# A change to a kernel

A Trainium2 kernel in raw Bass. Each change is traced through the code before it is run; then its result is given, and at the end why.

## The inputs

From the reference program:

~~~python
kernel_name = 'mk_adaln_d1_jaxref_r8_2682d9'
_drawn_inputs = setup_inputs
def setup_inputs(seed: int=0):
    np.random.seed(seed)
    _w = jnp.asarray
    def _L0_attn_setup():
        import jax, jax.numpy as jnp
        import numpy as np
        DIM_IN, DIM_K, DIM_V, NH = (128, 128, 128, 16)
        DK, DV = (DIM_K // NH, DIM_V // NH)
        key = jax.random.key(seed)
        kx, kq, kk, kv = jax.random.split(key, 4)
        x = jax.random.normal(kx, (4, 256, DIM_IN), dtype=jnp.float32)
        Wq = jax.random.normal(kq, (DIM_K, DIM_IN), dtype=jnp.float32) / np.sqrt(DIM_IN)
        Wk = jax.random.normal(kk, (DK, DIM_IN), dtype=jnp.float32) / np.sqrt(DIM_IN)
        Wv = jax.random.normal(kv, (DV, DIM_IN), dtype=jnp.float32) / np.sqrt(DIM_IN)
        return {'x': x, 'Wq': Wq, 'Wk': Wk, 'Wv': Wv}
    _L0_attn_in = _L0_attn_setup()
    def _L0_ffn_setup():
        import jax, jax.numpy as jnp
        import numpy as np
        TOP_K = 2
        key = jax.random.key(seed)
        ks = jax.random.split(key, 6)
        B, T, H, E, F = (2, 256, 128, 8, 512)
        s = 0.02
        return {'hidden_states': jax.random.normal(ks[0], (B, T, H), dtype=jnp.float32), 'router_w': jax.random.normal(ks[1], (E, H), dtype=jnp.float32) * s, 'w1': jax.random.normal(ks[2], (E, F, H), dtype=jnp.float32) * s, 'b1': jax.random.normal(ks[3], (E, F), dtype=jnp.float32) * s, 'w2': jax.random.normal(ks[4], (E, H, F), dtype=jnp.float32) * s, 'b2': jax.random.normal(ks[5], (E, H), dtype=jnp.float32) * s}
    _L0_ffn_in = _L0_ffn_setup()
    _L0_c = _w((lambda *s: np.random.randn(*s).astype(np.float32) * 0.05)(8, 128))
    _L0_wmod = _w((lambda *s: np.random.randn(*s).astype(np.float32) * 0.05)(128, 6 * 128) * 128 ** (-0.5))
    _d = {'L0_attn_x': _L0_attn_in['x'], 'L0_attn_Wq': _L0_attn_in['Wq'], 'L0_attn_Wk': _L0_attn_in['Wk'], 'L0_attn_Wv': _L0_attn_in['Wv'], 'L0_ffn_router_w': _L0_ffn_in['router_w'], 'L0_ffn_w1': _L0_ffn_in['w1'], 'L0_ffn_b1': _L0_ffn_in['b1'], 'L0_ffn_w2': _L0_ffn_in['w2'], 'L0_ffn_b2': _L0_ffn_in['b2'], 'L0_c': _L0_c, 'L0_wmod': _L0_wmod}
    _x0 = _d['L0_attn_x']
    _d['L0_attn_x'] = jax.random.normal(jax.random.fold_in(jax.random.key(seed), 1), (8, 512, 128), dtype=_x0.dtype)
    del _x0
    return _d
def setup_inputs(seed=0):
    import zlib
    import numpy as np
    out = dict(_drawn_inputs(seed))
    spreads = {}
    factors = {'L0_ffn_router_w': 6.366,
     'L0_ffn_w1': 6.052,
     'L0_ffn_b1': 8.0,
     'L0_ffn_w2': 5.951,
     'L0_ffn_b2': 8.0}
    for name, (base, spread) in spreads.items():
        noise = np.random.default_rng([zlib.crc32(name.encode()), seed]).standard_normal(out[name].shape)
        drawn = base * np.exp(spread * noise) if base else spread * noise
        out[name] = jnp.asarray(drawn.astype(out[name].dtype))
    for name, factor in factors.items():
        out[name] = (out[name] * factor).astype(out[name].dtype)
    return out
~~~

## The kernel

This version passes the check below. Parts that the changes do not touch are left out, as marked.

~~~python
import math
import concourse.bass as bass
from concourse import mybir
from contextlib import ExitStack
FP32 = mybir.dt.float32
BF16 = mybir.dt.bfloat16
I32 = mybir.dt.int32
ALU = mybir.AluOpType
ACT = mybir.ActivationFunctionType
AX = mybir.AxisListType
B, S, D = 8, 512, 128
NH, DK = 16, 8
T = S // 128
NT = B * T
E, F = 8, 512
FC = F // 128
TS = 128
CHUNK = (6, 2)
TILES = [(2 * n * S + E * (TS - 1)) // TS for n in CHUNK]
NTILES = sum(TILES)
CAP = [n * S + TS for n in CHUNK]
ROW = D + 2
G = 4
NG = NH // G
SCALE = DK ** -0.5
EPS = 1e-5
QUAD = 32
CONSTS = 4 * 128 + E + NT
# ... lines 29 to 43 stand in the diff
    def link(self, ins):
        ins.then_inc(self.sem, 1)
        self.at = self.at + 1
        self.eng.wait_ge(self.sem, START + self.at)
        if self.passed:
            self.eng.sem_inc(self.passed, 1)
# ... lines 50 to 54 left out
def pipeline(eng, count, stages, depth=2, lead=True):
# ... lines 56 to 69 left out
def adaln_block(nc, x, wq_t, wk_t, wv_t, router_t, w1_t, b1_t, w2_t, b2, c_t, wmod, constants, shift_rows, fill_rows, out):
# ... lines 71 to 77 left out
    with ctx:
        def sb(name, shape, dt=FP32):
            return ctx.enter_context(nc.sbuf_tensor(name, shape, dt))
        semaphores = {name: ctx.enter_context(nc.semaphore(name)) for name in (SEMAPHORES + FROM_ZERO).split()}
        sem = semaphores.get
        X = sb("X", [128, NT, D])
        consts = sb("consts", [128, CONSTS])
        ident, before, ones = (consts[:, 128 * n:128 * (n + 1)] for n in range(3))
# ... lines 86 to 99 left out
        mod_row = sb("mod_row", [128, B, 4, D])
        GA, SB, CB, GB = range(4)
        eps = sb("eps", [128, 1])
        zero = sb("zero", [128, 1])
        ps = ctx.enter_context(nc.psum_tensor("ps", [128, 8 * 512], FP32))
        def bank(n, count=1):
            return ps[:, 512 * n:512 * (n + count)]
        Q = [sb(f"Q{p}", [128, NH, S], BF16) for p in (0, 1)]
        K = [sb(f"K{p}", [128, 2, S], BF16) for p in (0, 1)]
# ... lines 109 to 118 left out
        col_done, row_done, row_out = sem("col_done"), sem("row_done"), sem("row_out")
# ... lines 120 to 122 left out
        def load_operands(eng, b, p, loaded, begin=0, end=3):
# ... lines 124 to 176 left out
        diag = sb("diag", [D, B, 4, D])
# ... lines 178 to 242 left out
        SETS = 4
        parts = [sb(f"parts{n}", [D, 2, 3, S], BF16) for n in range(SETS)]
# ... lines 245 to 267 left out
                    def normalize(b, k):
                        p = k % 2
                        eng.wait_ge(xT_done, START + b - 1)
                        for t in range(T):
                            eng.tensor_scalar(xn[p][:, t, :], one(X, b * T + t), ln_mean[:, bass.ds(b * T + t, 1)],
                                              ln_rstd[:, bass.ds(b * T + t, 1)], ALU.subtract, ALU.mult).then_inc(xn_done, 1)
# ... lines 274 to 374 left out
        att = [sb(f"att{p}", [128, T, D]) for p in (0, 1)]
        P = [sb(f"P{p}", [128, G, S]) for p in (0, 1)]
        neg_max = [sb(f"neg_max{p}", [128, G * T]) for p in (0, 1)]
        neg_max_T = [sb(f"neg_max_T{p}", [G * T, 128]) for p in (0, 1)]
# ... lines 379 to 385 stand in the diff
            flat = flat if flat.dtype == FP32 else flat.bitcast(FP32)
            part = flat[:, at:at + math.prod(shape)]
            if len(shape) == 2:
                part = part.rearrange("p (a b) -> p a b", a=shape[0])
            if len(shape) == 3:
                part = part.rearrange("p (a b c) -> p a b c", a=shape[0], b=shape[1])
            return part
        in_diag, in_parts, in_Q = "d b k e -> d (b k e)", "d i k s -> d (i k s)", "p h s -> p (h s)"
# ... lines 394 to 399 stand in the diff
        chosen = [sb(f"chosen{p}", [128, T, E]) for p in (0, 1)]
        best = [sb(f"best{p}", [128, 2, T]) for p in (0, 1)]
        second = [sb(f"second{p}", [128, T]) for p in (0, 1)]
# ... lines 403 to 414 left out
        passed_e = sb("passed_e", [128, max(TILES), E])
        expert_f, tile_of = sb("expert_f", [128, max(TILES)]), sb("tile_of", [128, max(TILES)])
        tile_expert = sb("tile_expert", [1, NTILES], I32)
# ... lines 418 to 446 stand in the diff
        scattered = [sem(f"scattered{p}") for p in range(YD)]
        to_set, w_copied, xsT_done, xsT_out, up_done, gelu_done, down_done, y_out, share_done, weight_own = (
            sem(n) for n in ("to_set", "w_copied", "xsT_done", "xsT_out", "up_done", "gelu_done", "down_done", "y_out", "share_done",
                             "weight_own"))
        first_done, mix_own, sum_done = sem("first_done"), sem("mix_own"), sem("sum_done")
        y_loaded = [sem(f"y_loaded{p}") for p in range(CD)]
        out_stored = [sem(f"out_stored{p}") for p in range(CD)]
        LAST = B - 1
# ... lines 455 to 458 left out
        def tokens_of(b):
            return slice(b * T, (b + 1) * T)
        def chunk_of(b):
            return 0 if b < CHUNK[0] else 1
        def batch_at(g, n):
            b = (g - n) // NG - 1
            return b if (g - n) % NG == 0 and 0 <= b < B else None
        def ring_order():
            units = [("maximum", 0, n // G, n % G) for n in range(G * T)] + [("maxima turned", 0)]
            units += [("maximum", 1, n // G, n % G) for n in range(G * T)]
            for g in range(GROUPS):
                for s in range(T):
                    for j in range(G):
                        if g + 2 < GROUPS:
# ... lines 473 to 497 stand in the diff
            if unit in USED_AT:
                eng.wait_ge(ring_used, START + USED_AT[unit] + 1)
            else:
                eng.wait_ge(ring_copied, START + COPIED_AT[unit] + 1)
        def wait_free(eng, *unit):
            if unit in LATE_UNITS:
                n = LATE_UNITS.index(unit)
                if n:
                    wait_taken(eng, *LATE_UNITS[n - 1])
            elif RING_AT[unit] >= RING:
                wait_taken(eng, *UNITS[RING_AT[unit] - RING])
        def wait_full(eng, *unit):
            eng.wait_ge(ring_full, START + RING_AT[unit] + 1)
# ... lines 511 to 517 stand in the diff
            these = tokens_of(b)
            even, odd, tmp = ln_stats[:, these, 1], ln_stats[:, these, 4], newton[:, these]
            own = Chain(eng, var2_done, b * VAR_OPS)
# ... lines 521 to 586 left out
        def slots(eng, b):
            p, c = b % 2, chunk_of(b)
            n = (b - c * CHUNK[0]) * T
            own = Chain(eng, slot_own, slot_ops(b))
            wait_taken(eng, "ranks", b)
            for t in range(T):
                own.link(eng.tensor_tensor(runs[c][:, n + t + 1, :], runs[c][:, n + t, :], rk[p][:, 1, t, :], ALU.add))
            own.link(eng.tensor_tensor(slot_of[:], rk[p][:, 0, :, :], runs[c][:, n:n + T, :], ALU.add))
            own.link(eng.tensor_tensor(slot_in[:], hot[p][:], slot_of[:, None, :, :].to_broadcast([128, 2, T, E]), ALU.mult))
            over_last(own, b, slot_f[:], slot_in[:], ALU.add, four[:], two[:])
            own.link(eng.tensor_copy(slot[p][:], slot_f[:]))
        def route(eng, b, t):
            p = b % 2
            eng.wait_ge(slot_own, START + slot_ops(b + 1))
            for k in range(2):
                eng.indirect_dma_start(h_sorted[chunk_of(b)], bass.IndirectOffsetOnAxis(ap=slot[p][:, k, t:t + 1], axis=0),
                                       hs[p][:, t, :], None).then_inc(routed[p], 16)
# ... lines 604 to 640 left out
        with nc.Block() as block:
            @block.sync
            def _(eng):
                def shift(g):
                    eng.wait_ge(max_split, START + (g + 1) * 4)
# ... lines 646 to 651 stand in the diff
                        at = eng.value_load(fill_at[0:1, c, e:e + 1], min_val=0, max_val=E * CAP[c] - TS)
# ... lines 653 to 660 stand in the diff
                            eng.wait_ge(routed[p], (CHUNK[0] + c * CHUNK[1]) // 2 * (2 * T * 16))
                    if t >= XD:
                        eng.wait_ge(to_set, START + t - XD + 1)
                    at = eng.value_load(tile_row[0:1, t:t + 1], min_val=0, max_val=E * CAP[c] + (E - 1) * TS)
                    eng.dma_start(xs[t % XD][:], h_sorted[c][bass.ds(at, TS), :]).then_inc(tile_loaded[t % XD], 16)
                def load_y(b):
                    if b in (0, CHUNK[0]):
                        for p in range(YD):
                            eng.wait_ge(scattered[p], 16 * tiles_at(p, YD, TILES[0] if b == 0 else NTILES))
                    if b >= CD:
                        eng.wait_ge(mix_own, START + (b - CD + 1) * MIX_OPS)
# ... lines 672 to 683 stand in the diff
                    b = g // NG + 1
                    refill = g % NG == 0 and 2 <= b < B
# ... lines 686 to 697 stand in the diff
                        store(STORE_AT[t])
                stores_left = [b for b in range(CHUNK[0]) if TILES[0] + 14 + 3 * b >= NTILES]
                loads_left = [b for b in range(CHUNK[0]) if not any(b in of for t, of in LOAD_Y_AT.items() if t < NTILES)]
# ... lines 701 to 710 left out
            def _(eng):
                def maximum(g, s, j):
                    if g % NG == 0 and s == 0 and j == 0:
                        eng.wait_ge(batch_loaded[buffer_of(g)], START + (g // NG // 2 + 1) * (16 * LOADS))
                    unit = ("maximum", g, s, j)
                    wait_free(eng, *unit)
                    for q in range(128 // QUAD):
                        at = 128 * s + QUAD * q
# ... lines 719 to 725 left out
                def scores(g, s, u):
# ... lines 727 to 731 left out
                    for j in range(2):
                        for q in range(128 // QUAD):
                            at = 128 * s + QUAD * q
                            ins = eng.matmul(bank(2 * u + j)[QUAD * q:QUAD * (q + 1), :], K[p][:, 1, at:at + QUAD],
                                             Q[p][:, g % NG * G + 2 * u + j, :], start=True, stop=True, tile_position=(0, QUAD * q))
                    ins.then_inc(score_done, 1)
                def values(g, s):
                    if s == 0 and g > 0:
                        eng.wait_ge(att_out, START + g)
                    eng.wait_ge(exp_done, START + (g * T + s) * 2 + 2)
                    for j in range(G):
# ... lines 743 to 754 stand in the diff
                        eng.wait_ge(row_out, START + b - 3)
                    eng.matmul(bank(b % 4), ones, diag[:, b, :, :].rearrange("p k d -> p (k d)"), start=True, stop=True).then_inc(row_done, 1)
                def turn_batch(b):
                    eng.wait_ge(rows_own, START + (b + 1) * ROWS_OPS)
                    wait_free(eng, "rows turned", b)
                    for t in range(T):
                        ins = eng.transpose(ring_bank("rows turned", b)[:, 128 * t:128 * (t + 1)], hs[b % 2][:, t, 0:D], ident)
                    ins.then_inc(ring_full, 1)
                def logits(b):
                    wait_taken(eng, "rows turned", b)
                    wait_free(eng, "logits", b)
                    for t in range(T):
                        ins = eng.matmul(ring_bank("logits", b)[:, E * t:E * (t + 1)], hT2[:, 128 * t:128 * (t + 1)], rw[:, 0:E],
                                         start=True, stop=True)
                    ins.then_inc(ring_full, 1)
                def ranks(b):
                    eng.wait_ge(top_own, START + b * TOP_OPS + TOP_OPS - 1)
                    wait_free(eng, "ranks", b)
                    flat = chosen[b % 2][:].rearrange("p t e -> p (t e)")
                    eng.matmul(ring_bank("ranks", b)[:, 0:T * E], before, flat, start=True, stop=True)
                    eng.matmul(ring_bank("ranks", b)[:, T * E:2 * T * E], ones, flat, start=True, stop=True).then_inc(ring_full, 1)
# ... lines 776 to 789 left out
                def down(t):
# ... lines 791 to 794 left out
                    for c in range(FC):
                        ins = eng.matmul(bank(DOWN_BANK[t % 2])[:, 0:D], hid[t % HD][:, c, :], W2[:, bass.ds(e, 1), c, :].rearrange("p a d -> p (a d)"),
# ... lines 797 to 807 left out
                for g in range(GROUPS):
                    for s in range(T):
                        for j in range(G):
                            if g + 2 < GROUPS:
# ... lines 812 to 863 stand in the diff
                        eng.wait_ge(pv_done, START + g * T + s - 1)
                    eng.wait_ge(score_done, START + (g * T + s) * 2 + u + 1)
                    nc.scalar.activation(P[s % 2][:, 2 * u:2 * u + 2, :], bank(2 * u, 2).rearrange("p (j t) -> p j t", j=2),
                                         ACT.Exp, bias=zero[:], scale=SCALE).then_inc(exp_done, 1)
                def normalize_rows(b, tokens):
                    eng.wait_ge(rstd2_own, START + (b + 1) * NEWTON_OPS)
                    if b >= 2:
                        eng.wait_ge(rows_own, START + (b - 1) * ROWS_OPS)
                    for t in tokens:
# ... lines 873 to 878 stand in the diff
                def logits_out(b):
                    wait_full(eng, "logits", b)
                    nc.scalar.copy(lg[b % 2][:].rearrange("p t e -> p (t e)"), ring_bank("logits", b)[:, 0:T * E]).then_inc(ring_copied, 1)
                def ranks_out(b):
                    wait_full(eng, "ranks", b)
                    if b >= 2:
                        eng.wait_ge(slot_own, START + slot_ops(b - 1))
                    nc.scalar.copy(rk[b % 2][:].rearrange("p a t e -> p (a t e)"), ring_bank("ranks", b)[:, 0:2 * T * E]).then_inc(ring_copied, 1)
# ... lines 887 to 893 left out
                def first_rows(b):
                    eng.wait_ge(weight_own, START + 3)
                    eng.wait_ge(y_loaded[b % CD], START + (b // CD + 1) * 16)
                    if b >= CD:
                        eng.wait_ge(mix_own, START + (b - CD + 1) * MIX_OPS)
                    for t in range(T):
# ... lines 900 to 939 stand in the diff
                        nc.scalar.preload_act_table(ACT.Gelu)
                    if t in COMBINE_AT:
                        first_rows(COMBINE_AT[t])
                for b in range(CHUNK[0], B):
                    first_rows(b)
            @block.vector
            def _(eng):
                def take_maximum(g, s, j):
# ... lines 948 to 969 stand in the diff
                        eng.bn_stats(ln_stats[:, b * T + t, :], X[:, b * T + t, :]).then_inc(stat_own, 1)
                def weights(t):
                    e = eng.value_load(tile_expert[0:1, t:t + 1], min_val=0, max_val=E - 1)
                    if t >= HD:
# ... lines 974 to 977 left out
                def transposed(t):
# ... lines 979 to 984 left out
                    row = xs[t % XD]
                    eng.scalar_tensor_tensor(to_now[t % XD][:], row[:, D + 1:D + 2], own_expert[:, t:t + 1], row[:, D:D + 1],
                                             ALU.not_equal, ALU.add).then_inc(to_set, 1)
                def results(t):
# ... lines 989 to 995 stand in the diff
                    own.link(eng.reciprocal(weight[:, :, 0], share_den[:]))
# ... lines 997 to 1025 stand in the diff
                                top_two(Chain(eng, top_own, b * TOP_OPS + k), b, k)
# ... lines 1027 to 1034 stand in the diff
                eng.wait_ge(experts_loaded, START + 4 * 16)
                eng.wait_ge(meta_own, START + META_OPS)
                for t in range(AHEAD):
# ... lines 1038 to 1044 stand in the diff
                    if t + AHEAD == TILES[0]:
                        eng.wait_ge(meta_own, START + 2 * META_OPS)
# ... lines 1047 to 1068 stand in the diff
                for b in range(CHUNK[0], B):
                    mix(b)
            @block.gpsimd
            def _(eng):
                def split(g):
# ... lines 1074 to 1077 left out
                    eng.sem_inc(passed, 1)
                    split_in_three(own, neg_max_T[g % 2][:], max_rest[g % 2][:], [max_parts[g % 2][:, part, :] for part in range(3)])
                def scatter(t):
# ... lines 1081 to 1091 stand in the diff
                eng.memset(minus_half[:], -0.5).then_inc(begun, 1)
                eng.wait_ge(row_out, START + B)
                eng.wait_ge(begun, START + 3)
                for g in range(GROUPS):
# ... lines 1096 to 1109 left out
                    if batch_at(g, 2) is not None:
                        rows(eng, batch_at(g, 2))
                    if batch_at(g, 6) is not None:
# ... lines 1113 to 1125 stand in the diff
                    if b >= CHUNK[0] or TILES[0] + 7 + 3 * b >= NTILES:
                        sum_rows(b)
def kernel(L0_attn_x, L0_attn_Wq, L0_attn_Wk, L0_attn_Wv, L0_ffn_router_w, L0_ffn_w1, L0_ffn_b1, L0_ffn_w2, L0_ffn_b2,
# ... lines 1129 to 1170 left out
~~~

## The check

Each version is built for the chip and then run in the instruction-level simulator with its race detector on. The run must end, and the outputs must be finite and agree with the reference within bounds. A version can fail by a data race, a semaphore race, a deadlock, NaN or inf, wrong values, a read of memory that it has not written, or a refusal by the build. The simulator fills memory that was never written with NaN and refuses most reads of bytes that still belong to an earlier tile. The race detector takes semaphore waits and drains, with what follows from them, as order. Queue order serves between TensorE's matmuls and transposes, except in the row-tile case below; on another engine it does not order a compute instruction's write after an earlier compute instruction's read, whatever the distance. It also counts as data races, when nothing orders them, two engines on one PSUM bank and 32-partition quadrant, reads included; two matmuls from different row tiles of one tiling mode into one bank and quadrant; and two Pool instructions in which different Q7 cores both read or both write the same 16 partitions, the cores being counted from each operand's start partition. A wait on an engine's compute instruction covers its earlier compute instructions. Most reads of SBUF or PSUM bytes last written under another tensor's name are refused, padding included.

## Change 1, to the kernel above

~~~diff
--- before.py
+++ after.py
@@ -29,15 +29,15 @@
 START = 64
 SEMAPHORES = """
     xn_done xT_done hT_done proj_done hi_done rest_done mid_done lo_done v_set v_copied ring_full ring_used ring_copied
-    score_done exp_done pv_done att_out recip_done xn2_done rows_own top_own slot_own meta_own begun to_set share_done
+    score_done exp_done pv_done att_out xn2_done rows_own top_own slot_own meta_own begun to_set share_done
     w_copied xsT_done xsT_out up_done gelu_done down_done y_out weight_own x_arrived0 x_arrived1 x_arrived2 x_arrived3
-    batch_loaded0 batch_loaded1 stored0 stored1 stored2 stored3 shift_loaded0 shift_loaded1 spare_filled filled
+    batch_loaded0 batch_loaded1 stored0 stored1 stored2 stored3 shift_loaded0 shift_loaded1 regrouped0 regrouped1 spare_filled filled
     tile_loaded0 tile_loaded1 tile_loaded2 tile_loaded3 tile_loaded4 tile_loaded5 tile_loaded6 tile_loaded7
     y_loaded0 y_loaded1 y_loaded2 y_loaded3 out_stored0 out_stored1 out_stored2 out_stored3 c_loaded loaded experts_loaded passed
     dve_own silu_exp silu_done mod_own diag_done mod_out col_done row_done row_out const_set op_set rows_loaded
     stat_own var_done std_done var2_done rstd2_own max_split x1_own first_done mix_own sum_done
 """
-FROM_ZERO = "routed0 routed1 scattered0 scattered1 scattered2 scattered3"
+FROM_ZERO = "routed0 routed1 scattered0 scattered1 scattered2 scattered3 scattered4 scattered5 scattered6 scattered7"
 class Chain:
     def __init__(self, eng, sem, at=0, passed=None):
         self.eng, self.sem, self.at, self.passed = eng, sem, at, passed
@@ -379,7 +379,8 @@
         max_rest = [sb(f"max_rest{p}", [G * T, 128]) for p in (0, 1)]
         max_parts = [sb(f"max_parts{p}", [G * T, 3, 128], BF16) for p in (0, 1)]
         att_u = [sb(f"att_u{p}", [128, S]) for p in (0, 1)]
-        recip = [sb(f"recip{p}", [128, T, G]) for p in (0, 1)]
+        recip = [sb(f"recip{p}", [128, T, NH]) for p in (0, 1)]
+        sums_T = [sb(f"sums_T{p}", [NH, S]) for p in (0, 1)]
         gated = sb("gated", [128, T, D])
         def carved(tensor, order, at, *shape):
             flat = tensor[:].rearrange(order)
@@ -394,6 +395,7 @@
         xn2 = [carved(diag, in_diag, 512 * p, T, D) for p in (0, 1)]
         hT2 = carved(diag, in_diag, 1024, S)
         hs = [carved(diag, in_diag, 1536 + T * ROW * p, T, ROW) for p in (0, 1)]
+        heads_T = [carved(diag, in_diag, 1536 + 2 * T * ROW + S * p, S) for p in (0, 1)]
         lg = [sb(f"lg{p}", [128, T, E]) for p in (0, 1)]
         rk = [sb(f"rk{p}", [128, 2, T, E]) for p in (0, 1)]
         hot = [sb(f"hot{p}", [128, 2, T, E]) for p in (0, 1)]
@@ -418,29 +420,31 @@
         tile_row = sb("tile_row", [1, NTILES], I32)
         fill_at = sb("fill_at", [1, 2, E], I32)
         own_expert = sb("own_expert", [128, NTILES])
-        XD, YD, HD, UD = 8, 4, 4, 3
+        XD, YD, HD, UD = 8, 8, 4, 3
         xs = [sb(f"xs{p}", [128, ROW]) for p in range(XD)]
         to_now = [sb(f"to_now{p}", [128, 1], I32) for p in range(XD)]
         w1_now = [carved(parts[p], in_parts, 0, F + FC + D) for p in range(HD)]
         hid = [carved(parts[p], in_parts, 644, FC, TS) for p in range(HD)]
         xsT = [carved(parts[p], in_parts, 1156, TS) for p in range(HD)]
-        ys = [carved(parts[p], in_parts, 1284, D) for p in range(YD)]
+        ys = [sb(f"ys{p}", [128, D]) for p in range(YD)]
         CD = 4
         y = [carved(Q[p // 2], in_Q, 2048 * (p % 2), T, 2, D) for p in range(CD)]
         first = [carved(Q[p // 2], in_Q, 2048 * (p % 2) + 1024, T, D) for p in range(CD)]
         res = [carved(Q[p // 2], in_Q, 2048 * (p % 2) + 1536, T, D) for p in range(CD)]
         RING = 3
+        REGROUPS = (G + 1) * 16
         GROUPS = B * NG
-        X1_OPS, VAR_OPS, NEWTON_OPS, ROWS_OPS, TOP_OPS, META_OPS, MIX_OPS = 2, 8, 6, 3, 13, 18, T + 1
+        X1_OPS, VAR_OPS, NEWTON_OPS, ROWS_OPS, TOP_OPS, META_OPS, MIX_OPS = 3, 8, 6, 3, 13, 18, 2 * T
         ON_DVE = (B - 2, B - 1)
         def slot_ops(end):
             return sum(7 + (1 if b in ON_DVE else 3) for b in range(end))
-        ring_full, ring_used, ring_copied, score_done, exp_done, pv_done, att_out, recip_done = (
-            sem(n) for n in ("ring_full", "ring_used", "ring_copied", "score_done", "exp_done", "pv_done", "att_out", "recip_done"))
+        ring_full, ring_used, ring_copied, score_done, exp_done, pv_done, att_out = (
+            sem(n) for n in ("ring_full", "ring_used", "ring_copied", "score_done", "exp_done", "pv_done", "att_out"))
         max_split, x1_own, var2_done, rstd2_own, xn2_done, rows_own, top_own, slot_own, meta_own, begun = (
             sem(n) for n in ("max_split", "x1_own", "var2_done", "rstd2_own", "xn2_done", "rows_own", "top_own", "slot_own",
                              "meta_own", "begun"))
         shift_loaded = [sem(f"shift_loaded{p}") for p in (0, 1)]
+        regrouped = [sem(f"regrouped{p}") for p in (0, 1)]
         routed = [sem(f"routed{p}") for p in (0, 1)]
         spare_filled, filled = sem("spare_filled"), sem("filled")
         tile_loaded = [sem(f"tile_loaded{p}") for p in range(XD)]
@@ -473,25 +477,26 @@
                             units.append(("maximum", g + 2, s, j))
                         if s == 0 and j == 1 and g + 1 < GROUPS:
                             units.append(("maxima turned", g + 1))
-                        if s == 2 and j == 1 and g > 0:
-                            units.append(("sums turned", g - 1))
+                        if s == 2 and j == 1 and batch_at(g, 0) is not None:
+                            units.append(("sums turned", batch_at(g, 0)))
+                        if s == 2 and j == 3 and batch_at(g, 0) is not None:
+                            units.append(("heads turned", batch_at(g, 0)))
+                        if s == 3 and j == 3 and batch_at(g, 2) is not None:
+                            units.append(("rows turned", batch_at(g, 2)))
+                        if s == 1 and j == 3 and batch_at(g, 3) is not None:
+                            units.append(("logits", batch_at(g, 3)))
                         if s == 1 and j == 3 and batch_at(g, 4) is not None:
                             units.append(("ranks", batch_at(g, 4)))
-                        if s == 3 and j == 3 and batch_at(g, 2) is not None:
-                            units.append(("rows turned", batch_at(g, 2)))
-                        if s == 1 and j == 1 and batch_at(g, 3) is not None:
-                            units.append(("logits", batch_at(g, 3)))
-            return units + [("sums turned", GROUPS - 1)]
-        COPIED = ("rows turned", "logits", "ranks")
+            return units
+        COPIED = ("maxima turned", "heads turned", "rows turned", "logits", "ranks")
         UNITS = ring_order()
-        LATE_UNITS = [("ranks", LAST - 1), ("rows turned", LAST), ("logits", LAST), ("ranks", LAST)]
+        LATE_UNITS = [("ranks", LAST - 1), ("sums turned", LAST), ("heads turned", LAST), ("rows turned", LAST), ("logits", LAST), ("ranks", LAST)]
         RING_AT = {unit: n for n, unit in enumerate(UNITS + LATE_UNITS)}
-        USED_AT = {unit: n for n, unit in enumerate(u for u in UNITS if u[0] not in COPIED)}
+        USED_AT = {unit: n for n, unit in enumerate(u for u in UNITS + LATE_UNITS if u[0] not in COPIED)}
         COPIED_AT = {unit: n for n, unit in enumerate(u for u in UNITS + LATE_UNITS if u[0] in COPIED)}
         LATE_BANK = 3
-        LAST_BANK = 4 + RING_AT["sums turned", GROUPS - 1] % RING
-        TURN_BANK = [n for n in (4, 5, 6) if n != LAST_BANK]
-        DOWN_BANK = [LAST_BANK, 7]
+        TURN_BANK = [4, 5]
+        DOWN_BANK = [6, 7]
         def ring_bank(*unit):
             return bank(LATE_BANK) if unit in LATE_UNITS else bank(4 + RING_AT[unit] % RING)
         def wait_taken(eng, *unit):
@@ -511,7 +516,10 @@
         def add_attention(eng, b):
             own = Chain(eng, x1_own, b * X1_OPS)
             x1, ga = X[:, tokens_of(b), :], mod_row[:, b, None, GA, :].to_broadcast([128, T, D])
-            wait_taken(eng, "sums turned", b * NG + NG - 1)
+            wait_taken(eng, "heads turned", b)
+            wait_taken(eng, "sums turned", b)
+            by_head = att[b % 2][:].rearrange("p t (h d) -> p t h d", h=NH)
+            own.link(eng.tensor_tensor(by_head, by_head, recip[b % 2][:, :, :, None].to_broadcast([128, T, NH, DK]), ALU.mult))
             own.link(eng.tensor_tensor(gated[:], att[b % 2][:], ga, ALU.mult))
             own.link(eng.tensor_tensor(x1, x1, gated[:], ALU.add))
         def variance(eng, b):
@@ -646,6 +654,15 @@
                     for blk in range(3):
                         at = QUAD * blk + 24
                         eng.dma_start(Q[buffer_of(g)][at:at + 1, heads_of(g), :], max_parts[g % 2][:, blk, :]).then_inc(shift_loaded[g % 2], 16)
+                def regroup(g):
+                    b, m = g // NG, g % NG
+                    eng.wait_ge(att_out, START + g + 1)
+                    if m == 0 and b >= 2:
+                        wait_full(eng, "heads turned", b - 2)
+                    for j in range(G):
+                        at = (m * G + j) * DK
+                        eng.dma_start(heads_T[b % 2][at:at + DK, :], att_u[g % 2][QUAD * j:QUAD * j + DK, :]).then_inc(regrouped[g % 2], 16)
+                    eng.dma_start(sums_T[b % 2][m * G:(m + 1) * G, :], att_u[g % 2][DK:128:QUAD, :]).then_inc(regrouped[g % 2], 16)
                 def fill(c):
                     eng.wait_ge(meta_own, START + (c + 1) * META_OPS)
                     for e in range(E):
@@ -653,8 +670,9 @@
                         eng.dma_start(h_sorted[c][bass.ds(at, TS), :], fill_rows[TS * e:TS * (e + 1), :]).then_inc(filled, 16)
                 def load_tile(t):
                     c = 0 if t < TILES[0] else 1
+                    if t == TILES[0]:
+                        fill(1)
                     if t == c * TILES[0]:
-                        fill(c)
                         eng.wait_ge(filled, START + (c + 1) * E * 16)
                         eng.wait_ge(spare_filled, START + 32)
                         for p in (0, 1):
@@ -672,12 +690,13 @@
                     eng.dma_start(y[b % CD], y_rows[b * 2 * S:(b + 1) * 2 * S, :].rearrange("(t p n) d -> p t n d", p=128, n=2)
                                   ).then_inc(y_loaded[b % CD], 16)
                 def store(b):
-                    eng.wait_ge(sum_done, START + b + 1)
+                    eng.wait_ge(sum_done, START + (b + 1) * T)
                     eng.dma_start(out_rows[b * S:(b + 1) * S, :].rearrange("(t p) d -> p t d", p=128), res[b % CD]).then_inc(out_stored[b % CD], 16)
                 shift(0)
                 for k in range(SETS):
                     eng.wait_ge(stored[k], START + B // SETS * STORES)
                 load_operands(eng, 1, 1, batch_loaded, 0, 3)
+                eng.wait_ge(row_out, START + B)
                 for c in range(2):
                     eng.dma_start(h_sorted[c][E * CAP[c]:, :], fill_rows[E * TS:, :]).then_inc(spare_filled, 16)
                 for g in range(GROUPS):
@@ -686,12 +705,18 @@
                     if refill:
                         eng.wait_ge(pv_done, START + g * T)
                         load_operands(eng, b, b % 2, batch_loaded, 0, 1)
+                    if g > 0 and g + 1 < GROUPS:
+                        regroup(g - 1)
                     if g + 1 < GROUPS:
                         shift(g + 1)
                     if refill:
                         load_operands(eng, b, b % 2, batch_loaded, 1, 3)
+                fill(0)
+                regroup(GROUPS - 2)
                 for t in range(NTILES):
                     load_tile(t)
+                    if t == 1:
+                        regroup(GROUPS - 1)
                     for b in LOAD_Y_AT.get(t, ()):
                         load_y(b)
                     if t in STORE_AT:
@@ -743,12 +768,19 @@
                         ins = eng.matmul(bank(7)[QUAD * j:QUAD * (j + 1), :], V[buffer_of(g)][:, s, :], P[s % 2][:, j, :],
                                          start=(s == 0), stop=(s == T - 1), tile_position=(0, QUAD * j))
                     ins.then_inc(pv_done, 1)
-                def back(g):
-                    eng.wait_ge(att_out, START + g + 1)
-                    wait_free(eng, "sums turned", g)
+                def turn_sums(b):
+                    for p in (0, 1):
+                        eng.wait_ge(regrouped[p], START + (b + 1) * (NG // 2) * REGROUPS)
+                    wait_free(eng, "sums turned", b)
                     for t in range(T):
-                        ins = eng.transpose(ring_bank("sums turned", g)[:, 128 * t:128 * (t + 1)],
-                                            att_u[g % 2][:, 128 * t:128 * (t + 1)], ident)
+                        ins = eng.transpose(ring_bank("sums turned", b)[:, NH * t:NH * (t + 1)],
+                                            sums_T[b % 2][:, 128 * t:128 * (t + 1)], ident[0:NH, 0:NH])
+                    ins.then_inc(ring_full, 1)
+                def turn_heads(b):
+                    wait_free(eng, "heads turned", b)
+                    for t in range(T):
+                        ins = eng.transpose(ring_bank("heads turned", b)[:, 128 * t:128 * (t + 1)],
+                                            heads_T[b % 2][:, 128 * t:128 * (t + 1)], ident)
                     ins.then_inc(ring_full, 1)
                 def modulation_row(b):
                     if b >= 4:
@@ -812,52 +844,58 @@
                                 maximum(g + 2, s, j)
                             if j % 2 == 0:
                                 scores(g, s, j // 2)
+                            if s == 2 and j == 1 and batch_at(g, 0) is not None:
+                                turn_sums(batch_at(g, 0))
+                            if s == 2 and j == 3 and batch_at(g, 0) is not None:
+                                turn_heads(batch_at(g, 0))
+                            if s == 3 and j == 3 and batch_at(g, 2) is not None:
+                                turn_batch(batch_at(g, 2))
+                            if s == 1 and j == 3 and batch_at(g, 3) is not None:
+                                logits(batch_at(g, 3))
+                            if s == 1 and j == 3 and batch_at(g, 4) is not None:
+                                ranks(batch_at(g, 4))
                             if s > 0 and j == G - 1:
                                 values(g, s - 1)
                             if s == 0 and j == 1 and g > 0:
                                 values(g - 1, T - 1)
                             if s == 0 and j == 1 and g + 1 < GROUPS:
                                 turn_maxima(g + 1)
-                            if s == 2 and j == 1 and g > 0:
-                                back(g - 1)
-                            if s == 1 and j == 3 and batch_at(g, 4) is not None:
-                                ranks(batch_at(g, 4))
-                            if s == 3 and j == 3 and batch_at(g, 2) is not None:
-                                turn_batch(batch_at(g, 2))
-                            if s == 1 and j == 1 and batch_at(g, 3) is not None:
-                                logits(batch_at(g, 3))
                 values(GROUPS - 1, T - 1)
                 eng.wait_ge(experts_loaded, START + 4 * 16)
-                eng.wait_ge(ring_used, START + len(USED_AT) - 1)
-                eng.wait_ge(ring_copied, START + len(COPIED_AT) - len(LATE_UNITS))
+                eng.wait_ge(ring_used, START + USED_AT["sums turned", LAST])
+                eng.wait_ge(ring_copied, START + COPIED_AT["ranks", LAST - 1])
                 eng.wait_ge(meta_own, START + META_OPS)
                 turn_rows(0)
                 turn_rows(1)
                 up(0)
-                back(GROUPS - 1)
-                wait_taken(eng, "sums turned", GROUPS - 1)
                 for t in range(NTILES):
                     if t + 2 < NTILES:
                         turn_rows(t + 2)
                     if t + 1 < NTILES:
                         up(t + 1)
+                    if t == 0:
+                        eng.wait_ge(att_out, START + GROUPS)
                     if t == TILES[0]:
                         eng.wait_ge(meta_own, START + 2 * META_OPS)
                     down(t)
-                    if t == 0:
+                    if t == 1:
                         ranks(LAST - 1)
-                    if t == 8:
+                    if t == 3:
+                        turn_sums(LAST)
+                    if t == 5:
+                        turn_heads(LAST)
+                    if t == 15:
                         turn_batch(LAST)
-                    if t == 10:
+                    if t == 18:
                         logits(LAST)
-                    if t == 14:
+                    if t == 24:
                         ranks(LAST)
             @block.scalar
             def _(eng):
                 def out_of_bank(g):
                     eng.wait_ge(pv_done, START + (g + 1) * T)
                     if g >= 2:
-                        wait_taken(eng, "sums turned", g - 2)
+                        eng.wait_ge(regrouped[g % 2], START + g // 2 * REGROUPS)
                     nc.scalar.copy(att_u[g % 2][:], bank(7)).then_inc(att_out, 1)
                 def exponentials(g, s, u):
                     if u == 0 and g * T + s >= 2:
@@ -873,6 +911,16 @@
                         n = b * T + t
                         nc.scalar.activation(xn2[b % 2][:, t, :], X[:, n, :], ACT.Identity, bias=shift2[:, n:n + 1],
                                              scale=rstd2[:, n:n + 1]).then_inc(xn2_done, 1)
+                def maxima_out(g):
+                    wait_full(eng, "maxima turned", g)
+                    if g >= 2:
+                        eng.wait_ge(max_split, START + (g - 1) * 4)
+                    nc.scalar.copy(neg_max_T[g % 2][:], ring_bank("maxima turned", g)[0:G * T, 0:128]).then_inc(ring_copied, 1)
+                def heads_out(b):
+                    wait_full(eng, "heads turned", b)
+                    if b >= 2:
+                        eng.wait_ge(x1_own, START + (b - 1) * X1_OPS)
+                    nc.scalar.copy(att[b % 2][:].rearrange("p t d -> p (t d)"), ring_bank("heads turned", b)).then_inc(ring_copied, 1)
                 def turned(b):
                     wait_full(eng, "rows turned", b)
                     nc.scalar.copy(hT2, ring_bank("rows turned", b)).then_inc(ring_copied, 1)
@@ -900,40 +948,47 @@
                         nc.scalar.activation(first[b % CD][:, t, :], y[b % CD][:, t, 0, :], ACT.Copy,
                                              scale=weight[:, b * T + t, 0:1]).then_inc(first_done, 1)
                 nc.scalar.preload_act_table(ACT.Exp)
+                maxima_out(0)
                 for b in range(B):
                     eng.wait_ge(row_done, START + b + 1)
                     nc.scalar.copy(mod_row[:, b, :, :].rearrange("p k d -> p (k d)"), bank(b % 4)).then_inc(row_out, 1)
                 for g in range(GROUPS):
                     for s in range(T):
                         for u in range(2):
+                            if s == 3 and u == 0 and batch_at(g, 0) is not None:
+                                heads_out(batch_at(g, 0))
+                            if s == 0 and u == 0 and batch_at(g, 3) is not None:
+                                turned(batch_at(g, 3))
+                            if s == 2 and u == 0 and batch_at(g, 3) is not None:
+                                logits_out(batch_at(g, 3))
+                            if s == 2 and u == 0 and batch_at(g, 4) is not None:
+                                ranks_out(batch_at(g, 4))
                             exponentials(g, s, u)
                             if s == 0 and u == 0 and g > 0:
                                 out_of_bank(g - 1)
+                            if s == 0 and u == 0 and g + 1 < GROUPS:
+                                maxima_out(g + 1)
                             if s == 0 and u == 1 and batch_at(g, 2) is not None:
                                 normalize_rows(batch_at(g, 2), (0, 1))
                             if s == 1 and u == 0 and batch_at(g, 2) is not None:
                                 normalize_rows(batch_at(g, 2), (2, 3))
-                            if s == 0 and u == 0 and batch_at(g, 3) is not None:
-                                turned(batch_at(g, 3))
-                            if s == 1 and u == 1 and batch_at(g, 3) is not None:
-                                logits_out(batch_at(g, 3))
-                            if s == 2 and u == 0 and batch_at(g, 4) is not None:
-                                ranks_out(batch_at(g, 4))
                 out_of_bank(GROUPS - 1)
                 nc.scalar.preload_act_table(ACT.Gelu)
                 for t in range(NTILES):
                     gelu(t)
-                    if t == 1:
+                    if t == 2:
                         ranks_out(LAST - 1)
-                    if t == 7:
+                    if t == 6:
+                        heads_out(LAST)
+                    if t == 11:
                         normalize_rows(LAST, range(T))
-                    if t == 9:
+                    if t == 16:
                         turned(LAST)
-                    if t == 11:
+                    if t == 19:
                         logits_out(LAST)
-                    if t == 15:
+                    if t == 25:
                         ranks_out(LAST)
-                    if t == 20:
+                    if t == 30:
                         nc.scalar.preload_act_table(ACT.Exp)
                         eng.wait_ge(top_own, START + B * TOP_OPS)
                         nc.scalar.activation(share[:], gap[:], ACT.Exp, bias=zero[:]).then_inc(share_done, 1)
@@ -948,22 +1003,12 @@
                     wait_full(eng, "maximum", g, s, j)
                     eng.tensor_reduce(neg_max[g % 2][:, j * T + s:j * T + s + 1], ring_bank("maximum", g, s, j), AX.X, ALU.max,
                                       negate=True).then_inc(ring_used, 1)
-                def take_turned(g):
-                    wait_full(eng, "maxima turned", g)
-                    if g >= 2:
-                        eng.wait_ge(max_split, START + (g - 1) * 4)
-                    eng.tensor_copy(neg_max_T[g % 2][:], ring_bank("maxima turned", g)[0:G * T, 0:128]).then_inc(ring_used, 1)
-                def normalize(g):
-                    b = g // NG
-                    sums = ring_bank("sums turned", g).rearrange("p (t j c) -> p t j c", t=T, j=G)
-                    wait_full(eng, "sums turned", g)
-                    eng.reciprocal(recip[g % 2][:], sums[:, :, :, DK]).then_inc(recip_done, 1)
-                    eng.wait_ge(recip_done, START + g + 1)
-                    if g % NG == 0 and b >= 2:
+                def take_sums(b):
+                    wait_full(eng, "sums turned", b)
+                    if b >= 2:
                         eng.wait_ge(x1_own, START + (b - 1) * X1_OPS)
-                    at = g % NG * G * DK
-                    eng.tensor_tensor(att[b % 2][:, :, at:at + G * DK].rearrange("p t (j d) -> p t j d", j=G), sums[:, :, :, 0:DK],
-                                      recip[g % 2][:, :, :, None].to_broadcast([128, T, G, DK]), ALU.mult).then_inc(ring_used, 1)
+                    sums = ring_bank("sums turned", b)[:, 0:T * NH].rearrange("p (t h) -> p t h", t=T)
+                    eng.reciprocal(recip[b % 2][:], sums).then_inc(ring_used, 1)
                 def stats(b):
                     eng.wait_ge(x1_own, START + (b + 1) * X1_OPS)
                     for t in range(T):
@@ -989,7 +1034,7 @@
                     if t >= YD:
                         eng.wait_ge(scattered[t % YD], 16 * (t // YD))
                     eng.wait_ge(down_done, START + t + 1)
-                    eng.tensor_tensor(ys[t % YD], bank(DOWN_BANK[t % 2])[:, 0:D], w1_now[t % HD][:, F + FC:], ALU.add).then_inc(y_out, 1)
+                    eng.tensor_tensor(ys[t % YD][:], bank(DOWN_BANK[t % 2])[:, 0:D], w1_now[t % HD][:, F + FC:], ALU.add).then_inc(y_out, 1)
                 def weigh(own):
                     eng.wait_ge(share_done, START + 1)
                     own.link(eng.tensor_scalar(share_den[:], share[:], 1.0, None, ALU.add))
@@ -997,29 +1042,28 @@
                     own.link(eng.tensor_tensor(weight[:, :, 1], weight[:, :, 0], share[:], ALU.mult))
                 def mix(b):
                     p = b % CD
-                    eng.wait_ge(first_done, START + (b + 1) * T)
                     if b >= CD:
                         eng.wait_ge(out_stored[p], START + b // CD * 16)
                     for t in range(T):
+                        eng.wait_ge(first_done, START + b * T + t + 1)
                         eng.scalar_tensor_tensor(res[p][:, t, :], y[p][:, t, 1, :], weight[:, b * T + t, 1:2],
                                                  first[p][:, t, :], ALU.mult, ALU.add).then_inc(mix_own, 1)
-                    eng.wait_ge(mix_own, START + b * MIX_OPS + T)
-                    eng.tensor_tensor(res[p], res[p], mod_row[:, b, None, GB, :].to_broadcast([128, T, D]), ALU.mult).then_inc(mix_own, 1)
+                    for t in range(T):
+                        eng.wait_ge(mix_own, START + b * MIX_OPS + t + 1)
+                        eng.tensor_tensor(res[p][:, t, :], res[p][:, t, :], mod_row[:, b, GB, :], ALU.mult).then_inc(mix_own, 1)
                 for g in (0, 1):
                     for n in range(G * T):
                         take_maximum(g, n // G, n % G)
-                    if g == 0:
-                        take_turned(0)
                 for g in range(GROUPS):
+                    if g == GROUPS - 2:
+                        number_tiles(eng, 0)
                     for s in range(T):
                         for j in range(G):
                             if g + 2 < GROUPS:
                                 take_maximum(g + 2, s, j)
-                            if s == 0 and j == 1 and g + 1 < GROUPS:
-                                take_turned(g + 1)
-                            if s == 2 and j == 1 and g > 0:
-                                normalize(g - 1)
-                            if s == 0 and j == 3 and batch_at(g, 1) is not None:
+                            if s == 2 and j == 1 and batch_at(g, 0) is not None:
+                                take_sums(batch_at(g, 0))
+                            if s == 1 and j == 3 and batch_at(g, 1) is not None:
                                 stats(batch_at(g, 1))
                             if s >= 2 and batch_at(g, 3) is not None:
                                 b, k = batch_at(g, 3), 4 * (s - 2) + j
@@ -1027,8 +1071,6 @@
                             if 4 * s + j < 5 and batch_at(g, 4) is not None:
                                 b, k = batch_at(g, 4), 8 + 4 * s + j
                                 top_two(Chain(eng, top_own, b * TOP_OPS + k), b, k)
-                    if g == GROUPS - 2:
-                        number_tiles(eng, 0)
                 own = Chain(eng, top_own, (LAST - 1) * TOP_OPS + 8)
                 for k in range(8, TOP_OPS):
                     top_two(own, LAST - 1, k)
@@ -1038,7 +1080,6 @@
                     weights(t)
                 transposed(0)
                 transposed(1)
-                normalize(GROUPS - 1)
                 for t in range(NTILES):
                     if t + 2 < NTILES:
                         transposed(t + 2)
@@ -1047,22 +1088,25 @@
                     if t + AHEAD < NTILES:
                         weights(t + AHEAD)
                     results(t)
-                    if t == 1:
+                    if t == 3:
+                        slots(eng, LAST - 1)
+                    if t == 4:
+                        take_sums(LAST)
+                    if t == 7:
                         add_attention(eng, LAST)
-                    if t == 2:
-                        slots(eng, LAST - 1)
+                    if t == 8:
                         stats(LAST)
-                    if t == 8:
+                    if t == 12:
                         rows(eng, LAST)
-                    if t == 12:
+                    if t == 21:
                         own = Chain(eng, top_own, LAST * TOP_OPS)
                         for k in range(TOP_OPS):
                             top_two(own, LAST, k)
-                    if t == 16:
+                    if t == 27:
                         slots(eng, LAST)
-                    if t == 18:
+                    if t == 30:
                         number_tiles(eng, 1)
-                    if t == 22:
+                    if t == 33:
                         weigh(Chain(eng, weight_own))
                     if t in COMBINE_AT:
                         mix(COMBINE_AT[t])
@@ -1081,11 +1125,16 @@
                     eng.wait_ge(to_set, START + t + 1)
                     eng.wait_ge(y_out, START + t + 1)
                     eng.indirect_dma_start(y_rows, bass.IndirectOffsetOnAxis(ap=to_now[t % XD][:], axis=0),
-                                           ys[t % YD], None).then_inc(scattered[t % YD], 16)
+                                           ys[t % YD][:], None).then_inc(scattered[t % YD], 16)
                 def sum_rows(b):
                     p = b % CD
-                    eng.wait_ge(mix_own, START + (b + 1) * MIX_OPS)
-                    eng.tensor_tensor(res[p], res[p], X[:, tokens_of(b), :], ALU.add).then_inc(sum_done, 1)
+                    if b < CHUNK[0]:
+                        eng.wait_ge(mix_own, START + (b + 1) * MIX_OPS)
+                        eng.tensor_tensor(res[p], res[p], X[:, tokens_of(b), :], ALU.add).then_inc(sum_done, T)
+                    else:
+                        for t in range(T):
+                            eng.wait_ge(mix_own, START + b * MIX_OPS + T + t + 1)
+                            eng.tensor_tensor(res[p][:, t, :], res[p][:, t, :], X[:, b * T + t, :], ALU.add).then_inc(sum_done, 1)
                 split(0)
                 for c in range(2):
                     eng.tensor_scalar(runs[c][:, 0, :], to_end, float(CAP[c]), float(E * CAP[c]), ALU.mult, ALU.add).then_inc(begun, 1)
@@ -1113,13 +1162,13 @@
                         route(eng, batch_at(g, 6), 3)
                 for t in range(NTILES):
                     scatter(t)
-                    if t == 2:
+                    if 4 <= t < 4 + T:
+                        route(eng, LAST - 1, t - 4)
+                    if t == 9:
                         variance(eng, LAST)
                         newton_root(eng, LAST)
-                    if 3 <= t < 3 + T:
-                        route(eng, LAST - 1, t - 3)
-                    if 17 <= t < 17 + T:
-                        route(eng, LAST, t - 17)
+                    if 28 <= t < 28 + T:
+                        route(eng, LAST, t - 28)
                     if t - 1 in COMBINE_AT:
                         sum_rows(COMBINE_AT[t - 1])
                 for b in range(B):
~~~

### Trace

1. Hunks in order.
- Semaphores: `recip_done` goes; `regrouped0/1` and `scattered4..7` come.
- Buffers: `recip` is [128,4,16], `sums_T` [16,512] is new, `heads_T` is carved from `diag`, and `ys` gets 8 own tensors.
- Constants: X1_OPS 3, MIX_OPS 8, REGROUPS 80, YD 8.
- Ring: "sums turned" is per batch, "heads turned" is new, "maxima turned" moves to the copied class. There are six late units, TURN_BANK is [4,5], DOWN_BANK [6,7].
- `add_attention`: one more multiply.
- Sync: `regroup`, an earlier `fill(0)`, a `row_out` wait.
- TensorE: `turn_sums`, `turn_heads`, reordered calls.
- ScalarE: `maxima_out`, `heads_out`, new places.
- VectorE: `take_sums`, an earlier `number_tiles`, a per-row `mix`, new tail slots.
- Pool: `sum_rows` adds T or 1; routes move.

2. Ring order against the three engines. GROUPS=32. `batch_at(g,0)` gives g=4..28 and b=0..6. Offset 2 gives g=6..30, offset 3 gives 7..31, offset 4 gives 8..28 with b=0..5. So ranks(6) and all of batch 7 except its maxima are late. For g=8 the list runs: maxima turned 9 at s0j1, ranks 0 at s1j3, sums turned 1 at s2j1, heads turned 1 at s2j3. TensorE issues the same order. ScalarE copies maxima 9 at s0, ranks at s2u0, heads at s3u0. "rows turned" closes g≡2 and is copied at the next g, s0u0, before `maxima_out(g+1)`. Logits sit at g≡3 s1j3, copied at s2u0. VectorE consumes maxima and sums in order. Counts and indices agree.

3. Late units. TensorE runs ranks6 at t=1, sums7 at 3, heads7 at 5, rows7 at 15, logits7 at 18, ranks7 at 24. ScalarE copies at 2, 6, 16, 19, 25; VectorE takes sums at 4. Is any wait circular? turn_heads(7) needs sums taken, done after results(4), which needs down(4), issued at TensorE t=4. `add_attention(7)` at t=7 needs heads_out at ScalarE t=6. Newton is at Pool t=9, normalize at ScalarE t=11, rows at VectorE t=12, turn_batch at TensorE t=15. Each is later than its producer.

4. Does losing `take_turned` on VectorE expose `neg_max`? `take_maximum(g+2,...)` starts with `wait_full(eng, "maximum", g, s, j)`. Turned(g) precedes maximum(g+2,0,0) in TensorE order and raises `ring_full` first, so the wait covers that read. For `neg_max_T`, `maxima_out` waits `max_split >= START+(g-1)*4`, which is split(g-2) finished.

5. `regroup`. It waits `att_out >= START+g+1`. Four head copies and one row copy give 80, equal to REGROUPS. out_of_bank(2) wants `regrouped[0] >= START+80`, regroup(0). out_of_bank(17) wants 8*80 on parity 1, groups 1..15. out_of_bank(31) wants 15*80, through regroup(29). Can a later regroup fill an earlier count? regroup(g+2) waits for out_of_bank(g+2), which itself waited for regroup(g) in full, so each parity has one set in flight.

6. Sync's blocking order. turn_sums(b) at g=4b+4, s2j1 needs regroup(g-1), issued in sync's same g after `pv_done START+g*T`; that count is met at TensorE s0j1. shift(g+1) follows and is needed only at the next g. For batch 7, regroup(30) precedes the tile loop and regroup(31) follows load_tile(1). load_tile(0) needs routes of batches 0..5, issued without help from tile work. TensorE asks for 16*80 on each parity at t=3, so no cycle forms.

7. Bytes of `heads_T`: it starts at 1536+1040=2576 and ends at 3600, under 4096, and hs ends at 2576, so nothing overlaps. The earlier readers of `diag` are the modulation matmuls; sync's new `eng.wait_ge(row_out, START + B)` covers them. Rows (4m+j)*8 fill all 128 partitions. Reuse for b>=2 waits "heads turned" b-2, which also covers the earlier sums turn.

8. Values. Row 32j+8 is the sum, and slice 8:128:32 gives rows 8, 40, 72, 104, four of them. The stride is in dim 0, where a DMA takes its partition. `sums_T` row 4m+j is head h. The transpose of [16,128] with `ident[0:NH,0:NH]` gives 16 columns per t, and the reciprocal reads (t h). The heads transpose gives columns h*8+d, matching `by_head`. The 4-dim broadcast has the form that `slots` already gives Pool. Pool reads no PSUM here.

9. `add_attention` order. It waits for heads and sums taken. `heads_out` and `take_sums` both wait `x1_own` at (b-1)*3 before reuse. Each link waits for its own increment, so the in-place product is finished before `gated`.

10. `maxima_out(0)` now precedes the eight row copies. modulation_row(4) waits for a row copy. If TensorE issued the modulation rows before turn_maxima(0) this would be a hang. The deciding lines, 797 to 807, are left out. If maximum(1,...) comes before the modulation rows, the new position is required, since the ring would otherwise stay full.

11. PSUM. Before tiles, TensorE waits `ring_used >= START+USED_AT["sums turned",LAST]` and `ring_copied >= START+COPIED_AT["ranks",LAST-1]`, every normal unit. Bank 7 is freed by `att_out START+GROUPS` before down(0), hence before down(1). The late bank 3 was read by exponentials covered by values(31,3). Late units hand it over one by one through `wait_free`.

12. `ys` with YD=8: results(8) waits scattered[0] >= 16, scatter(0). results(77) waits scattered[5] >= 144, nine scatters. What of `to_now`, also 8 deep? transposed(t) overwrites the indices of scatter(t-8). With YD=4 the older results waits covered it; now results(t-3) covers only t-11. Any direct wait would be in lines 979 to 984, left out, so this remains a possible race.

13. `mix`: T products, then T scalings, 8 increments. Row t waits b*8+t+1. sum_rows(6) waits 48+4+t+1. For b<6 a single Pool instruction adds 4 to `sum_done`, and store waits (b+1)*4. The Trainium skill says compute semaphores increment by 1, so an increment of 4 carries some risk of refusal; as arithmetic it matches.

14. Early `number_tiles(eng, 0)` at g=30 needs slots of batch 5, whose ranks were turned at g=28. VectorE has already taken group 31's maxima and done stats(6), so Pool needs nothing from it. fill(0) waits `meta_own`. Added SBUF is about 8.5 KiB; the total cannot be formed from the printed lines.

15. Weighing. The printed dependencies, counts and values agree. The open places are TensorE's opening order, the hidden wait for `to_now`, the increment of 4, and the SBUF total. None is shown to fail. The riskiest new access is the DMA into `heads_T` over `diag`, closed by `eng.wait_ge(row_out, START + B)` and by `wait_full(eng, "heads turned", b - 2)`. The forecast is a pass, with a data race on `to_now` and a hang at the opening as the main doubts.

Verdict before the run: it passes the check (chance of passing: 70 in 100).

### Result

The version passed the check. It also gave the right result on a Trainium2 chip.

## Why change 1 passed

A near version failed with a data race:

~~~text
PsumBankConflict: PSUM bank conflict (core 0): PE WRITE(ps) and the earlier DVE READ(ps) both use PSUM bank 5, partitions 0-31, and nothing orders them: the earlier instruction is DVE instruction #226 and engine PE is only synchronized with DVE instructions through #224.
Prior Instruction I-14092 : DVE Reciprocal wait:S[ring_full]>=177 out=[dt.float32@recip0_set:[[64, 128], [1, 64]]] in=[dt.float32@ps_set+2560:[[4096, 128], [1, 64]]]  update:S[ring_used]++1
[cut]
~~~

From that version to this one:

~~~diff
--- before.py
+++ after.py
@@ -1062,5 +1062,5 @@
                             if g + 2 < GROUPS:
                                 take_maximum(g + 2, s, j)
-                            if s == 2 and j == 3 and batch_at(g, 0) is not None:
+                            if s == 2 and j == 1 and batch_at(g, 0) is not None:
                                 take_sums(batch_at(g, 0))
                             if s == 1 and j == 3 and batch_at(g, 1) is not None:
~~~

The easiest break was the shared order of `ring_used`. `USED_AT` numbers "maximum" and "sums turned" units as `ring_order` lists them, and `wait_taken` trusts that VectorE increments in that order. "sums turned" is listed at `s == 2 and j == 1`, and here `take_sums` stands at the same place, after `take_maximum(g + 2, s, j)`.

Batch 0 shows it. "sums turned" is ring unit 112, so bank 4 + 112 % 3 = 5, and its full wait is 64 + 113 = 177, as in the message. The next user of bank 5 is unit 115, "heads turned" 0. Its `wait_free` asks for `USED_AT` 106, that is `ring_used` 171.

With `take_sums` at `j == 3`, the 107th increment comes from the take of maximum(6, 2, 2), and the Reciprocal becomes the 109th. TensorE may then write bank 5 during the read. The message fits: the reader is #226, while PE is synchronized only through #224. The write is likely `turn_heads(0)`; the message does not name it.

The rule on two engines in one bank and quadrant comes from the checker's text and the Trainium skill's PSUM page. The order rule comes from the code. The near version on a chip: not run. This version was right on the chip.

The trace in hindsight. The forecast was right. 

Step 2 decided it with "VectorE consumes maxima and sums in order", the property the near version broke. It gave no position for `take_sums` and worked no count. Step 15 named the DMA into `heads_T` as riskiest, whereas the near run points to the ring.

Step 10 rested on the left-out opening order of TensorE, step 12 on the left-out part of `transposed`. The pass finds no hang at the opening, no race on `to_now`, no refusal of `then_inc(sum_done, T)`, and enough SBUF for this version.

To carry over. When units of several kinds share one ring and one counting semaphore, check that the consuming engine takes them in exactly the listed order: a take moved two maxima later lets another increment satisfy the wait that frees its bank.
